# DLRM tower with a CIN layer in raw Bass: gathers split into three field blocks, weight preparation evacuated by one engine and interleaved with the first tile, the two CIN sums in separate PSUM banks

A Trainium2 kernel in raw Bass, reviewed for correctness before it was run.

## The reference

~~~python
import numpy as np
import jax
import jax.numpy as jnp
def _softmax(x, axis=-1):
    return jax.nn.softmax(x, axis=axis)
def _gelu(x):
    return jax.nn.gelu(x, approximate=True)
def _silu(x):
    return jax.nn.silu(x)
def _sigmoid(x):
    return jax.nn.sigmoid(x)
def _layernorm(x, axis=-1, eps=1e-05):
    m = jnp.mean(x, axis=axis, keepdims=True)
    v = jnp.var(x, axis=axis, keepdims=True)
    return (x - m) / jnp.sqrt(v + eps)
def _scatter_add(tgt, idx, src, axis=0):
    return tgt.at[idx].add(src)
def _segment_sum(src, seg, n):
    return jax.ops.segment_sum(src, seg, n)
kernel_name = 'mk_dlrm_tower_d1_rec_r8_4a34a4'
def setup_inputs(seed: int=0):
    np.random.seed(seed)
    _w = jnp.asarray
    def _rec_inputs():
        import jax
        import jax.numpy as jnp
        _tk = jax.random.key(seed)
        dense_ctx = jax.random.normal(jax.random.fold_in(_tk, 190), (512, 16), jnp.float32)
        ids = jnp.stack([jax.random.randint(jax.random.fold_in(_tk, 200 + f), (512,), 0, v, jnp.int32) for f, v in enumerate([1250, 1250, 125000, 1250, 125000, 12500, 125000, 125000, 12500, 1250, 1000, 1250, 12500, 1250, 1000, 1250, 1000, 1250, 1000, 12500, 1000, 1000, 1000, 1250, 1000, 12500])], axis=1)
        tbl_0 = 0.05 * jax.random.normal(jax.random.fold_in(_tk, 500 + 0), (1250, 32), jnp.float32)
        tbl_1 = 0.05 * jax.random.normal(jax.random.fold_in(_tk, 500 + 1), (1250, 32), jnp.float32)
        tbl_2 = 0.05 * jax.random.normal(jax.random.fold_in(_tk, 500 + 2), (125000, 32), jnp.float32)
        tbl_3 = 0.05 * jax.random.normal(jax.random.fold_in(_tk, 500 + 3), (1250, 32), jnp.float32)
        tbl_4 = 0.05 * jax.random.normal(jax.random.fold_in(_tk, 500 + 4), (125000, 32), jnp.float32)
        tbl_5 = 0.05 * jax.random.normal(jax.random.fold_in(_tk, 500 + 5), (12500, 32), jnp.float32)
        tbl_6 = 0.05 * jax.random.normal(jax.random.fold_in(_tk, 500 + 6), (125000, 32), jnp.float32)
        tbl_7 = 0.05 * jax.random.normal(jax.random.fold_in(_tk, 500 + 7), (125000, 32), jnp.float32)
        tbl_8 = 0.05 * jax.random.normal(jax.random.fold_in(_tk, 500 + 8), (12500, 32), jnp.float32)
        tbl_9 = 0.05 * jax.random.normal(jax.random.fold_in(_tk, 500 + 9), (1250, 32), jnp.float32)
        tbl_10 = 0.05 * jax.random.normal(jax.random.fold_in(_tk, 500 + 10), (1000, 32), jnp.float32)
        tbl_11 = 0.05 * jax.random.normal(jax.random.fold_in(_tk, 500 + 11), (1250, 32), jnp.float32)
        tbl_12 = 0.05 * jax.random.normal(jax.random.fold_in(_tk, 500 + 12), (12500, 32), jnp.float32)
        tbl_13 = 0.05 * jax.random.normal(jax.random.fold_in(_tk, 500 + 13), (1250, 32), jnp.float32)
        tbl_14 = 0.05 * jax.random.normal(jax.random.fold_in(_tk, 500 + 14), (1000, 32), jnp.float32)
        tbl_15 = 0.05 * jax.random.normal(jax.random.fold_in(_tk, 500 + 15), (1250, 32), jnp.float32)
        tbl_16 = 0.05 * jax.random.normal(jax.random.fold_in(_tk, 500 + 16), (1000, 32), jnp.float32)
        tbl_17 = 0.05 * jax.random.normal(jax.random.fold_in(_tk, 500 + 17), (1250, 32), jnp.float32)
        tbl_18 = 0.05 * jax.random.normal(jax.random.fold_in(_tk, 500 + 18), (1000, 32), jnp.float32)
        tbl_19 = 0.05 * jax.random.normal(jax.random.fold_in(_tk, 500 + 19), (12500, 32), jnp.float32)
        tbl_20 = 0.05 * jax.random.normal(jax.random.fold_in(_tk, 500 + 20), (1000, 32), jnp.float32)
        tbl_21 = 0.05 * jax.random.normal(jax.random.fold_in(_tk, 500 + 21), (1000, 32), jnp.float32)
        tbl_22 = 0.05 * jax.random.normal(jax.random.fold_in(_tk, 500 + 22), (1000, 32), jnp.float32)
        tbl_23 = 0.05 * jax.random.normal(jax.random.fold_in(_tk, 500 + 23), (1250, 32), jnp.float32)
        tbl_24 = 0.05 * jax.random.normal(jax.random.fold_in(_tk, 500 + 24), (1000, 32), jnp.float32)
        tbl_25 = 0.05 * jax.random.normal(jax.random.fold_in(_tk, 500 + 25), (12500, 32), jnp.float32)
        _rk = jax.random.fold_in(_tk, 7)
        W_top1 = 0.0606339 * jax.random.normal(jax.random.fold_in(_tk, 801), (272, 512), jnp.float32)
        W_top2 = 0.0441942 * jax.random.normal(jax.random.fold_in(_tk, 802), (512, 256), jnp.float32)
        W_top3 = 0.0625 * jax.random.normal(jax.random.fold_in(_tk, 803), (256, 1), jnp.float32)
        b_top1 = jnp.zeros((512,), jnp.float32)
        b_top2 = jnp.zeros((256,), jnp.float32)
        return (dense_ctx, ids, tbl_0, tbl_1, tbl_2, tbl_3, tbl_4, tbl_5, tbl_6, tbl_7, tbl_8, tbl_9, tbl_10, tbl_11, tbl_12, tbl_13, tbl_14, tbl_15, tbl_16, tbl_17, tbl_18, tbl_19, tbl_20, tbl_21, tbl_22, tbl_23, tbl_24, tbl_25, W_top1, b_top1, W_top2, b_top2, W_top3)
    dense_ctx, ids, tbl_0, tbl_1, tbl_2, tbl_3, tbl_4, tbl_5, tbl_6, tbl_7, tbl_8, tbl_9, tbl_10, tbl_11, tbl_12, tbl_13, tbl_14, tbl_15, tbl_16, tbl_17, tbl_18, tbl_19, tbl_20, tbl_21, tbl_22, tbl_23, tbl_24, tbl_25, W_top1, b_top1, W_top2, b_top2, W_top3 = _rec_inputs()
    def _L0_rec_setup():
        import jax, jax.numpy as jnp
        import numpy as np
        M_FIELDS = 26
        H1 = 128
        H2 = 128
        BATCH = 256
        EMB_K = 32
        def _cin_layer(x_prev, x0, W, b):
            return jnp.einsum('bik,bjk,hij->bhk', x_prev, x0, W) + b[None, :, None]
        key = jax.random.key(seed)
        k0, k1, k2, k3, k4 = jax.random.split(key, 5)
        inputs = jax.random.normal(k0, (BATCH, M_FIELDS, EMB_K), dtype=jnp.float32)
        W1 = jax.random.normal(k1, (H1, M_FIELDS, M_FIELDS), dtype=jnp.float32) * 0.05
        b1 = jax.random.normal(k2, (H1,), dtype=jnp.float32) * 0.05
        W2 = jax.random.normal(k3, (H2, H1, M_FIELDS), dtype=jnp.float32) * 0.05
        b2 = jax.random.normal(k4, (H2,), dtype=jnp.float32) * 0.05
        return {'inputs': inputs, 'W1': W1, 'b1': b1, 'W2': W2, 'b2': b2}
    _L0_rec_all = _L0_rec_setup()
    _L0_rec_in = {k: v for k, v in _L0_rec_all.items() if k in ('W1', 'b1', 'W2', 'b2')}
    del _L0_rec_all
    return {'dense_ctx': dense_ctx, 'ids': ids, 'tbl_0': tbl_0, 'tbl_1': tbl_1, 'tbl_2': tbl_2, 'tbl_3': tbl_3, 'tbl_4': tbl_4, 'tbl_5': tbl_5, 'tbl_6': tbl_6, 'tbl_7': tbl_7, 'tbl_8': tbl_8, 'tbl_9': tbl_9, 'tbl_10': tbl_10, 'tbl_11': tbl_11, 'tbl_12': tbl_12, 'tbl_13': tbl_13, 'tbl_14': tbl_14, 'tbl_15': tbl_15, 'tbl_16': tbl_16, 'tbl_17': tbl_17, 'tbl_18': tbl_18, 'tbl_19': tbl_19, 'tbl_20': tbl_20, 'tbl_21': tbl_21, 'tbl_22': tbl_22, 'tbl_23': tbl_23, 'tbl_24': tbl_24, 'tbl_25': tbl_25, 'W_top1': W_top1, 'b_top1': b_top1, 'W_top2': W_top2, 'b_top2': b_top2, 'W_top3': W_top3, 'L0_rec_W1': _L0_rec_in['W1'], 'L0_rec_b1': _L0_rec_in['b1'], 'L0_rec_W2': _L0_rec_in['W2'], 'L0_rec_b2': _L0_rec_in['b2']}
def reference(dense_ctx, ids, tbl_0, tbl_1, tbl_2, tbl_3, tbl_4, tbl_5, tbl_6, tbl_7, tbl_8, tbl_9, tbl_10, tbl_11, tbl_12, tbl_13, tbl_14, tbl_15, tbl_16, tbl_17, tbl_18, tbl_19, tbl_20, tbl_21, tbl_22, tbl_23, tbl_24, tbl_25, W_top1, b_top1, W_top2, b_top2, W_top3, L0_rec_W1, L0_rec_b1, L0_rec_W2, L0_rec_b2):
    import jax
    import jax.numpy as jnp
    def _L0_rec_ref(inputs, W1, b1, W2, b2):
        import jax, jax.numpy as jnp
        import numpy as np
        M_FIELDS = 26
        H1 = 128
        H2 = 128
        BATCH = 256
        EMB_K = 32
        def _cin_layer(x_prev, x0, W, b):
            return jnp.einsum('bik,bjk,hij->bhk', x_prev, x0, W) + b[None, :, None]
        x1 = _cin_layer(inputs, inputs, W1, b1)
        x2 = _cin_layer(x1, inputs, W2, b2)
        res = jnp.concatenate([x1, x2], axis=1)
        return jnp.sum(res, axis=-1)
    e = jnp.stack([tbl_0[ids[:, 0]], tbl_1[ids[:, 1]], tbl_2[ids[:, 2]], tbl_3[ids[:, 3]], tbl_4[ids[:, 4]], tbl_5[ids[:, 5]], tbl_6[ids[:, 6]], tbl_7[ids[:, 7]], tbl_8[ids[:, 8]], tbl_9[ids[:, 9]], tbl_10[ids[:, 10]], tbl_11[ids[:, 11]], tbl_12[ids[:, 12]], tbl_13[ids[:, 13]], tbl_14[ids[:, 14]], tbl_15[ids[:, 15]], tbl_16[ids[:, 16]], tbl_17[ids[:, 17]], tbl_18[ids[:, 18]], tbl_19[ids[:, 19]], tbl_20[ids[:, 20]], tbl_21[ids[:, 21]], tbl_22[ids[:, 22]], tbl_23[ids[:, 23]], tbl_24[ids[:, 24]], tbl_25[ids[:, 25]]], axis=1)
    z = _L0_rec_ref(e, L0_rec_W1, L0_rec_b1, L0_rec_W2, L0_rec_b2)
    z = z.reshape(z.shape[0], -1)
    h = jnp.concatenate([z, dense_ctx], axis=1)
    h = jnp.maximum(h @ W_top1 + b_top1, 0.0)
    h = jnp.maximum(h @ W_top2 + b_top2, 0.0)
    y = h @ W_top3
    return y
_drawn_inputs = setup_inputs
def setup_inputs(seed=0):
    import zlib
    import numpy as np
    out = dict(_drawn_inputs(seed))
    spreads = {'b_top1': (0.0, 2.0), 'b_top2': (0.0, 0.8)}
    factors = {'tbl_0': 8.0,
     'tbl_1': 8.0,
     'tbl_2': 8.0,
     'tbl_3': 8.0,
     'tbl_4': 8.0,
     'tbl_5': 8.0,
     'tbl_6': 8.0,
     'tbl_7': 8.0,
     'tbl_8': 8.0,
     'tbl_9': 8.0,
     'tbl_10': 8.0,
     'tbl_11': 8.0,
     'tbl_12': 8.0,
     'tbl_13': 8.0,
     'tbl_14': 8.0,
     'tbl_15': 8.0,
     'tbl_16': 8.0,
     'tbl_17': 8.0,
     'tbl_18': 8.0,
     'tbl_19': 8.0,
     'tbl_20': 8.0,
     'tbl_21': 7.76,
     'tbl_22': 8.0,
     'tbl_23': 8.0,
     'tbl_24': 8.0,
     'tbl_25': 8.0,
     'L0_rec_W1': 8.0,
     'L0_rec_W2': 4.232,
     'dense_ctx': 6.13}
    for name, (base, spread) in spreads.items():
        noise = np.random.default_rng([zlib.crc32(name.encode()), seed]).standard_normal(out[name].shape)
        drawn = base * np.exp(spread * noise) if base else spread * noise
        out[name] = jnp.asarray(drawn.astype(out[name].dtype))
    for name, factor in factors.items():
        out[name] = (out[name] * factor).astype(out[name].dtype)
    return out
~~~

## The kernel before

This version passed the check below.

~~~python
from contextlib import ExitStack
import concourse.bass as bass
from concourse import mybir
ACT = mybir.ActivationFunctionType
ALU = mybir.AluOpType
F32 = mybir.dt.float32
I32 = mybir.dt.int32
P = 128
Q = 32
G = P // Q
def build(nc, dense, ids, tables, W_top1, b_top1, W_top2, b_top2, W_top3, W1, b1, W2, b2, out):
    BATCH, F = ids.shape
    E = tables[0].shape[1]
    H = W1.shape[0]
    ND = dense.shape[0]
    N1, N2 = W_top1.shape[1], W_top2.shape[1]
    M1, M2 = N1 // P, N2 // P
    TILES = BATCH // P
    assert E == Q and H == P and F == 26 and W_top1.shape[0] == 2 * H + ND
    NA, NC = 9, 8
    NAB = 2 * NA
    assert NAB + NC == F
    def tri(n):
        return n * (n + 1) // 2
    TA = tri(NA)
    XR = 2 * TA + tri(NC) + 1
    ONE = XR - 1
    AB = NA * NA
    YR = AB + NAB
    CAB = XR
    CPC = CAB + AB
    PAIRS = CPC + NAB * NC
    J = F + 1
    JY = NC + 1
    JXS, JYS = 32, 25
    NX, NY = G * JXS, G * JYS
    XG, YG = 4, 4
    XU, YU = Q // XG, Q // YG
    U1 = F
    with ExitStack() as ctx:
        def sb(name, shape, dt=F32):
            return ctx.enter_context(nc.sbuf_tensor(name, shape, dt))
        def sem(name):
            return ctx.enter_context(nc.semaphore(name))
        bank = [ctx.enter_context(nc.psum_tensor(f"bank{i}", [P, 512], F32)) for i in range(8)]
        ZB, H1A, H1B = 5, 6, 7
        ident = sb("ident", [P, P])
        ids_sb = sb("ids_sb", [P, TILES, F], I32)
        gathered = sb("gathered", [P, 2, F, E])
        xk = sb("xk", [P, 2, F, Q])
        DW = (G - 1) * J + JXS
        xdiag = [sb(f"xdiag{i}", [P, DW, Q]) for i in range(2)]
        prodx = [sb(f"prodx{i}", [P, XR, Q]) for i in range(2)]
        prody = [sb(f"prody{i}", [P, YR, Q]) for i in range(2)]
        tx = sb("tx", [P, J, P])
        ty = sb("ty", [P, JY, P])
        w1raw = sb("w1raw", [P, F, F])
        w1both = sb("w1both", [P, F, F])
        w1s = sb("w1s", [P, PAIRS])
        cw = sb("cw", [P, F, PAIRS])
        w1p = sb("w1p", [P, NC, YR])
        cx = sb("cx", [P, F, P])
        cy = sb("cy", [P, NC, P])
        zwx = sb("zwx", [P, P])
        zwab = sb("zwab", [P, P])
        zwp = sb("zwp", [P, NC, P])
        wt1 = sb("wt1", [P, 2, N1])
        wt1d = sb("wt1d", [ND, N1])
        wt2 = sb("wt2", [P, M1, N2])
        wt3 = sb("wt3", [P, M2])
        bt1 = sb("bt1", [P, M1])
        bt2 = sb("bt2", [P, M2])
        b2s = sb("b2s", [P, 2])
        dense_t = sb("dense_t", [ND, TILES, P])
        zs = sb("zs", [P, 2, P])
        h1s = sb("h1s", [P, M1, P])
        h2s = sb("h2s", [P, M2, P])
        ys = sb("ys", [1, TILES, G, Q])
        w2t = tx
        def at(t, off, *dims, rows=P, row0=0):
            width = 1
            for n in t.shape[1:]:
                width *= n
            return bass.AP(t, row0 * width + off, [[width, rows]] + [list(d) for d in dims])
        ids_loaded = sem("ids_loaded")
        w1_loaded = sem("w1_loaded")
        w2_loaded = [sem(f"w2_loaded{i}") for i in range(2)]
        dense_loaded = sem("dense_loaded")
        tower_loaded = sem("tower_loaded")
        ident_zero = sem("ident_zero")
        ident_ready = sem("ident_ready")
        ab_gathered = [sem(f"ab_gathered{i}") for i in range(2)]
        c_gathered = [sem(f"c_gathered{i}") for i in range(2)]
        x_transposed = sem("x_transposed")
        w1_step = sem("w1_step")
        w1_ready = sem("w1_ready")
        w1p_ready = sem("w1p_ready")
        b2_scaled = sem("b2_scaled")
        consts_ready = sem("consts_ready")
        prep_filled = sem("prep_filled")
        prep_out = [sem("prep_out_act"), sem("prep_out_dve")]
        orders_added = sem("orders_added")
        diag_ready = sem("diag_ready")
        prod_ready = sem("prod_ready")
        x_filled = sem("x_filled")
        y_filled = sem("y_filled")
        x_out = sem("x_out")
        y_out = sem("y_out")
        z_done = sem("z_done")
        z_out = sem("z_out")
        h1_done = sem("h1_done")
        h1_act = sem("h1_act")
        h1_dve = sem("h1_dve")
        h2_done = sem("h2_done")
        h2_act = sem("h2_act")
        h2_dve = sem("h2_dve")
        y_done = sem("y_done")
        tile_out = sem("tile_out")
        stored = sem("stored")
        late = [([w1s[:, 0:XR]], zwx[0:XR, :], XR), ([w1s[:, CAB:CAB + AB]], zwab[0:AB, :], AB)]
        for j0 in range(0, NC, 4):
            late.append(([w1p[:, j0 + i, :] for i in range(4)], zwp[0:YR, j0:j0 + 4, :], YR))
        W1_ONLY = len(late)
        for j0 in range(0, F, 4):
            n = min(4, F - j0)
            late.append(([at(cw, (j0 + i) * PAIRS, (1, XR)) for i in range(n)], cx[0:XR, j0:j0 + n, :], XR))
        for j0 in range(0, NC, 4):
            late.append(([at(cw, (NAB + j0 + i) * PAIRS + CAB, (1, AB)) for i in range(4)],
                         cy[0:AB, j0:j0 + 4, :], AB))
        U = U1 + len(late)
        def prep_bank(u):
            return bank[u % 8] if u < U1 else bank[5 + (u - U1) % 3]
        def by_dve(u):
            return u % 2 if u >= U1 + W1_ONLY else 0
        def emptied(eng, u):
            who = by_dve(u)
            eng.wait_ge(prep_out[who], sum(by_dve(v) == who for v in range(u + 1)))
        def empty_prep(eng, copy, who, lo, hi):
            for u in range(lo, hi):
                if by_dve(u) != who:
                    continue
                b = prep_bank(u)
                eng.wait_ge(prep_filled, u + 1)
                if u < U1:
                    c = copy(cw[:, u, :], b[:, 0:PAIRS])
                else:
                    src, dst, rows = late[u - U1]
                    n = len(src)
                    if n > 1:
                        c = copy(dst, b[0:rows, 0:n * P].rearrange("r (n h) -> r n h", n=n))
                    else:
                        c = copy(dst, b[0:rows, 0:P])
                c.then_inc(prep_out[who], 1)
        block = ctx.enter_context(nc.Block())
        @block.sync
        def _(sp):
            sp.dma_start(ids_sb[:, :, :], ids.rearrange("(t p) f -> p t f", p=P)).then_inc(ids_loaded, 16)
            sp.dma_start(w1raw[:, :, :], W1).then_inc(w1_loaded, 16)
            sp.dma_start(w1s[:, ONE:ONE + 1], b1.rearrange("(p o) -> p o", o=1)).then_inc(w1_loaded, 16)
            for n, c in enumerate((slice(0, NA), slice(NA, F))):
                sp.dma_start(w2t[:, c, :], W2[:, c, :]).then_inc(w2_loaded[n], 16)
            sp.dma_start(dense_t[:, :, :], dense).then_inc(dense_loaded, 16)
            sp.dma_start(wt1[:, :, :], W_top1[0:2 * H, :].rearrange("(c p) n -> p c n", p=P)).then_inc(tower_loaded, 16)
            sp.dma_start(wt1d[:, :], W_top1[2 * H:2 * H + ND, :]).then_inc(tower_loaded, 16)
            sp.dma_start(wt2[:, :, :], W_top2.rearrange("(p m) n -> p m n", m=M1)).then_inc(tower_loaded, 16)
            sp.dma_start(wt3[:, :], W_top3.rearrange("(p m) o -> p (m o)", m=M2)).then_inc(tower_loaded, 16)
            sp.dma_start(bt1[:, :], b_top1.rearrange("(p m) -> p m", m=M1)).then_inc(tower_loaded, 16)
            sp.dma_start(bt2[:, :], b_top2.rearrange("(p m) -> p m", m=M2)).then_inc(tower_loaded, 16)
            sp.dma_start(b2s[:, 0:1], b2.rearrange("(p o) -> p o", o=1)).then_inc(tower_loaded, 16)
            sp.wait_ge(tile_out, TILES)
            sp.dma_start(out.rearrange("(a n) o -> a (n o)", a=1),
                         ys[:, :, :, :].rearrange("a t g s -> a (t g s)")).then_inc(stored, 16)
            sp.wait_ge(stored, 16)
        @block.gpsimd
        def _(pool):
            nc.gpsimd.memset(ident[:, :], 0.0).then_inc(ident_zero, 1)
            pool.wait_ge(ident_zero, 1)
            nc.gpsimd.affine_select(out=ident[:, :], in_=ident[:, :], compare_op=ALU.not_equal, fill=1.0,
                                    base=0, pattern=[[-1, P]], channel_multiplier=1).then_inc(ident_ready, 1)
            pool.wait_ge(ids_loaded, 16)
            for t in range(TILES):
                for f in range(F):
                    if t >= 2 and f == 0:
                        pool.wait_ge(x_transposed, 2 * (t - 2) + 1)
                    if t >= 2 and f == NAB:
                        pool.wait_ge(x_transposed, 2 * (t - 2) + 2)
                    done = ab_gathered[t % 2] if f < NAB else c_gathered[t % 2]
                    pool.indirect_dma_start(gathered[:, t % 2, f, :], None, tables[f],
                                            bass.IndirectOffsetOnAxis(ids_sb[:, t, f:f + 1], axis=0)
                                            ).then_inc(done, 16)
        @block.tensor
        def _(pe):
            def weight_transposes(lo, hi):
                for v in range(lo, hi):
                    srcs, _, rows = late[v]
                    u = U1 + v
                    if v >= 3:
                        emptied(pe, u - 3)
                    for n, src in enumerate(srcs):
                        last = nc.tensor.transpose(prep_bank(u)[0:rows, n * P:(n + 1) * P], src, ident[:, :])
                    last.then_inc(prep_filled, 1)
            pe.wait_ge(w1_ready, 1)
            for c in range(F):
                if c in (0, NA):
                    pe.wait_ge(w2_loaded[c // NA], 16)
                if c >= 8:
                    emptied(pe, c - 8)
                nc.tensor.matmul(prep_bank(c)[:, 0:PAIRS], w2t[:, c, :], w1s[:, :],
                                 start=True, stop=True).then_inc(prep_filled, 1)
            emptied(pe, U1 - 1)
            pe.wait_ge(ident_ready, 1)
            pe.wait_ge(w1p_ready, 1)
            weight_transposes(0, W1_ONLY)
            def moments(t, lo, hi):
                d, px, py = xdiag[t % 2], prodx[t % 2], prody[t % 2]
                pe.wait_ge(diag_ready, t + 1)
                pe.wait_ge(prod_ready, t + 1)
                for s in range(lo, hi):
                    if s % XG == 0:
                        nx = XU * t + s // XG
                        if nx >= 3:
                            pe.wait_ge(x_out, nx - 2)
                    if s % YG == 0:
                        ny = YU * t + s // YG
                        if ny >= 2:
                            pe.wait_ge(y_out, ny - 1)
                    mx = nc.tensor.matmul(bank[nx % 3][0:XR, (s % XG) * NX:(s % XG + 1) * NX],
                                          at(px, s, (Q, XR)), at(d, s, (J * Q, G), (Q, JXS)),
                                          start=True, stop=True)
                    if s % XG == XG - 1:
                        mx.then_inc(x_filled, 1)
                    my = nc.tensor.matmul(bank[3 + ny % 2][0:YR, (s % YG) * NY:(s % YG + 1) * NY],
                                          at(py, s, (Q, YR)), at(d, (J - JYS) * Q + s, (J * Q, G), (Q, JYS)),
                                          start=True, stop=True)
                    if s % YG == YG - 1:
                        my.then_inc(y_filled, 1)
            def cin(t):
                pe.wait_ge(x_out, XU * (t + 1))
                pe.wait_ge(y_out, YU * (t + 1))
                if t:
                    pe.wait_ge(z_out, t)
                z = bank[ZB]
                terms = [(zwx[0:XR, :], tx[0:XR, F, :]), (zwab[0:AB, :], ty[0:AB, NC, :])]
                terms += [(zwp[0:YR, c, :], ty[0:YR, c, :]) for c in range(NC)]
                for n, (w, m) in enumerate(terms):
                    nc.tensor.matmul(z[:, 0:P], w, m, start=(n == 0), stop=(n == len(terms) - 1))
                terms = [(cx[0:XR, j, :], tx[0:XR, j, :]) for j in range(F)]
                terms += [(cy[0:AB, c, :], ty[0:AB, c, :]) for c in range(NC)]
                for n, (w, m) in enumerate(terms):
                    last = nc.tensor.matmul(z[:, P:2 * P], w, m, start=(n == 0), stop=(n == len(terms) - 1))
                last.then_inc(z_done, 1)
            def tower1(t):
                if t == 0:
                    pe.wait_ge(tower_loaded, 16 * 7)
                    pe.wait_ge(dense_loaded, 16)
                pe.wait_ge(z_out, t + 1)
                if t:
                    pe.wait_ge(tile_out, t)
                    pe.wait_ge(h2_dve, t)
                for m in range(M1):
                    h = bank[H1A if m < M1 // 2 else H1B][:, (m % 2) * P:(m % 2 + 1) * P]
                    for c in range(2):
                        nc.tensor.matmul(h, at(wt1, c * N1 + m, (M1, P)), zs[:, c, :], start=(c == 0), stop=False)
                    last = nc.tensor.matmul(h, at(wt1d, m, (M1, P), rows=ND),
                                            dense_t[:, t, :],
                                            start=False, stop=True)
                    if m % 2:
                        last.then_inc(h1_done, 1)
            def tower2(t):
                pe.wait_ge(h1_act, t + 1)
                pe.wait_ge(h1_dve, t + 1)
                for m in range(M2):
                    h = bank[H1A if m == 0 else H1B][:, 2 * P:3 * P]
                    for c in range(M1):
                        last = nc.tensor.matmul(h, at(wt2, c * N2 + m, (M2, P)), h1s[:, c, :],
                                                start=(c == 0), stop=(c == M1 - 1))
                    last.then_inc(h2_done, 1)
            def tower3(t):
                pe.wait_ge(h2_act, t + 1)
                pe.wait_ge(h2_dve, t + 1)
                for c in range(M2):
                    last = nc.tensor.matmul(bank[H1A][0:1, 3 * P:4 * P], wt3[:, c:c + 1], h2s[:, c, :],
                                            start=(c == 0), stop=(c == M2 - 1))
                last.then_inc(y_done, 1)
            moments(0, 0, Q)
            pe.wait_ge(orders_added, 4)
            weight_transposes(W1_ONLY, U - U1)
            emptied(pe, U - 2)
            emptied(pe, U - 1)
            cin(0)
            for t in range(1, TILES):
                moments(t, 0, Q // 4)
                tower1(t - 1)
                moments(t, Q // 4, Q)
                tower2(t - 1)
                cin(t)
                tower3(t - 1)
            for stage in (tower1, tower2, tower3):
                stage(TILES - 1)
        @block.scalar
        def _(act):
            def diagonal(t):
                d, x = xdiag[t % 2], xk[:, t % 2, :, :]
                if t >= 2:
                    act.wait_ge(y_filled, YU * (t - 1))
                elif t == 0:
                    act.wait_ge(consts_ready, 1)
                act.wait_ge(x_transposed, 2 * t + 2)
                for g in range(G):
                    last = nc.scalar.copy(d[g * Q:(g + 1) * Q, g * J + NAB:g * J + F, :],
                                          x[g * Q:(g + 1) * Q, NAB:F, :])
                last.then_inc(diag_ready, 1)
            def sums(t, lo, hi):
                for u in range(lo, hi):
                    n = XU * t + u
                    act.wait_ge(x_filled, n + 1)
                    if t and u == 0:
                        act.wait_ge(z_done, t)
                    nc.scalar.copy(
                        tx[0:XR, :, u * XG * G:(u + 1) * XG * G].rearrange("r j (s g) -> r s g j", s=XG),
                        bank[n % 3][0:XR, :].rearrange("r (s g j) -> r s g j", s=XG, g=G)[:, :, :, 0:J]
                    ).then_inc(x_out, 1)
                    act.wait_ge(y_filled, n + 1)
                    nc.scalar.copy(
                        ty[0:YR, :, u * YG * G:(u + 1) * YG * G].rearrange("r j (s g) -> r s g j", s=YG),
                        bank[3 + n % 2][0:YR, 0:YG * NY].rearrange("r (s g j) -> r s g j", s=YG, g=G)
                        [:, :, :, JYS - JY:JYS]
                    ).then_inc(y_out, 1)
            def z_rows(t):
                if t == 0:
                    act.wait_ge(b2_scaled, 1)
                act.wait_ge(z_done, t + 1)
                nc.scalar.copy(zs[:, 0, :], bank[ZB][:, 0:P])
                nc.scalar.activation(zs[:, 1, :], bank[ZB][:, P:2 * P], ACT.Identity,
                                     bias=b2s[:, 1:2]).then_inc(z_out, 1)
            def hidden1(t):
                act.wait_ge(h1_done, 2 * t + 1)
                for m in range(M1 // 2):
                    last = nc.scalar.activation(h1s[:, m, :], bank[H1A][:, m * P:(m + 1) * P], ACT.Relu,
                                                bias=bt1[:, m:m + 1])
                last.then_inc(h1_act, 1)
            def hidden2(t):
                act.wait_ge(h2_done, 2 * t + 1)
                nc.scalar.activation(h2s[:, 0, :], bank[H1A][:, 2 * P:3 * P], ACT.Relu,
                                     bias=bt2[:, 0:1]).then_inc(h2_act, 1)
            def result(t):
                act.wait_ge(y_done, t + 1)
                nc.scalar.copy(ys[:, t, :, :], bank[H1A][0:1, 3 * P:4 * P].rearrange("a (s g) -> a g s", g=G)
                               ).then_inc(tile_out, 1)
            empty_prep(act, nc.scalar.copy, 0, 0, U1 + W1_ONLY)
            diagonal(0)
            sums(0, 0, XU)
            empty_prep(act, nc.scalar.copy, 0, U1 + W1_ONLY, U)
            for t in range(1, TILES):
                diagonal(t)
                z_rows(t - 1)
                sums(t, 0, XU // 4)
                hidden1(t - 1)
                sums(t, XU // 4, XU)
                hidden2(t - 1)
                result(t - 1)
            for stage in (z_rows, hidden1, hidden2, result):
                stage(TILES - 1)
        @block.vector
        def _(dve):
            nc.vector.memset(xdiag[0][:, :, :], 0.0)
            nc.vector.memset(w1p[:, :, :], 0.0).then_inc(w1_step, 1)
            dve.wait_ge(w1_loaded, 32)
            nc.vector.tensor_tensor(w1both[:, :, :], w1raw[:, :, :], w1raw[:, :, :].rearrange("h p q -> h q p"),
                                    ALU.add).then_inc(w1_step, 1)
            dve.wait_ge(w1_step, 2)
            nc.vector.tensor_copy(at(w1both, 0, (F + 1, F)), at(w1raw, 0, (F + 1, F))).then_inc(w1_step, 1)
            dve.wait_ge(w1_step, 3)
            for q in range(NA):
                nc.vector.tensor_copy(at(w1s, tri(q), (TA, 2), (1, q + 1)),
                                      at(w1both, q * F, (NA * (F + 1), 2), (1, q + 1)))
            for q in range(NC):
                nc.vector.tensor_copy(at(w1s, 2 * TA + tri(q), (1, q + 1)),
                                      at(w1both, (NAB + q) * F + NAB, (1, q + 1)))
            nc.vector.tensor_copy(at(w1s, CAB, (NA, NA), (1, NA)), at(w1both, NA, (F, NA), (1, NA)))
            nc.vector.tensor_copy(at(w1s, CPC, (NC, NAB), (1, NC)),
                                  at(w1both, NAB, (F, NAB), (1, NC))).then_inc(w1_ready, 1)
            nc.vector.tensor_copy(at(w1p, AB, (YR, NC), (1, NAB)),
                                  at(w1both, NAB, (1, NC), (F, NAB))).then_inc(w1p_ready, 1)
            nc.vector.memset(xdiag[1][:, :, :], 0.0).then_inc(w1_step, 1)
            dve.wait_ge(w1_step, 4)
            for i in range(2):
                nc.vector.memset(prodx[i][:, ONE, :], 1.0)
                for g in range(G):
                    last = nc.vector.memset(xdiag[i][g * Q:(g + 1) * Q, g * J + F, :], 1.0)
            last.then_inc(consts_ready, 1)
            dve.wait_ge(tower_loaded, 16 * 7)
            nc.vector.tensor_scalar(b2s[:, 1:2], b2s[:, 0:1], float(E), None, ALU.mult).then_inc(b2_scaled, 1)
            def add_orders(step):
                second = step % 2
                if step == 0:
                    emptied(dve, U1 - 1)
                if step == 2:
                    dve.wait_ge(orders_added, 2)
                def add(dst, src, dims_dst, dims_src):
                    d = at(cw, dst, *dims_dst)
                    return nc.vector.tensor_tensor(d, d, at(cw, src, *dims_src), ALU.add)
                other_q = step < 2
                for q in range(NA):
                    n = q + 1 if other_q else q
                    if not n:
                        continue
                    if not second:
                        pa = (q * PAIRS + CAB, (NA, n)) if other_q else (CAB + NA * q, (PAIRS, n))
                        add(NA * PAIRS + tri(q), pa[0], ((PAIRS, NA), (1, n)), ((1, NA), pa[1]))
                        pb = ((NA + q) * PAIRS + CAB, (1, n)) if other_q else (NA * PAIRS + CAB + q, (PAIRS, n))
                        last = add(TA + tri(q), pb[0], ((PAIRS, NA), (1, n)), ((NA, NA), pb[1]))
                    else:
                        off, st = (q * PAIRS + CPC, NC) if other_q else (CPC + NC * q, PAIRS)
                        last = add(NAB * PAIRS + tri(q), off, ((TA, 2), (PAIRS, NC), (1, n)),
                                   ((NA * PAIRS + NA * NC, 2), (1, NC), (st, n)))
                if second:
                    for q in range(NC):
                        n = q + 1 if other_q else q
                        if n:
                            off, st = (((NAB + q) * PAIRS + CPC, 1) if other_q else (NAB * PAIRS + CPC + q, PAIRS))
                            last = add(2 * TA + tri(q), off, ((PAIRS, NAB), (1, n)), ((NC, NAB), (st, n)))
                else:
                    if other_q:
                        last = add(NAB * PAIRS + CAB, NA * PAIRS + CPC, ((NA, NA), (1, NA), (PAIRS, NC)),
                                   ((NC, NA), (PAIRS, NA), (1, NC)))
                    else:
                        last = add(NAB * PAIRS + CAB, CPC + NA * NC, ((NA, NA), (1, NA), (PAIRS, NC)),
                                   ((PAIRS, NA), (NC, NA), (1, NC)))
                last.then_inc(orders_added, 1)
            def products(t):
                b = t % 2
                x, px, py = xk, prodx[b], prody[b]
                x0 = b * F * Q
                dve.wait_ge(ab_gathered[b], 16 * NAB * (t // 2 + 1))
                if t >= 2:
                    dve.wait_ge(diag_ready, t - 1)
                nc.vector.transpose(at(x, x0, (1, NAB * Q)), at(gathered, x0, (1, NAB * Q))
                                    ).then_inc(x_transposed, 1)
                dve.wait_ge(x_transposed, 2 * t + 1)
                if t >= 2:
                    dve.wait_ge(y_filled, YU * (t - 1))
                for g in range(G):
                    nc.vector.tensor_copy(xdiag[b][g * Q:(g + 1) * Q, g * J:g * J + NAB, :],
                                          xk[g * Q:(g + 1) * Q, b, 0:NAB, :])
                nc.vector.tensor_copy(py[:, AB:YR, :], xk[:, b, 0:NAB, :])
                for q in range(NA):
                    nc.vector.tensor_tensor(at(px, tri(q) * Q, (TA * Q, 2), (Q, q + 1), (1, Q)),
                                            at(x, x0, (NA * Q, 2), (Q, q + 1), (1, Q)),
                                            at(x, x0 + q * Q, (NA * Q, 2), (0, q + 1), (1, Q)), ALU.mult)
                nc.vector.tensor_tensor(at(py, 0, (NA * Q, NA), (Q, NA), (1, Q)),
                                        at(x, x0, (Q, NA), (0, NA), (1, Q)),
                                        at(x, x0 + NA * Q, (0, NA), (Q, NA), (1, Q)), ALU.mult)
                xc = x0 + NAB * Q
                dve.wait_ge(c_gathered[b], 16 * NC * (t // 2 + 1))
                nc.vector.transpose(at(x, xc, (1, NC * Q)), at(gathered, xc, (1, NC * Q))
                                    ).then_inc(x_transposed, 1)
                dve.wait_ge(x_transposed, 2 * t + 2)
                for q in range(NC):
                    last = nc.vector.tensor_tensor(at(px, (2 * TA + tri(q)) * Q, (Q, q + 1), (1, Q)),
                                                   at(x, xc, (Q, q + 1), (1, Q)),
                                                   at(x, xc + q * Q, (0, q + 1), (1, Q)), ALU.mult)
                last.then_inc(prod_ready, 1)
            def hidden1(t):
                dve.wait_ge(h1_done, 2 * t + 2)
                for m in range(M1 // 2, M1):
                    last = nc.vector.tensor_scalar(h1s[:, m, :], bank[H1B][:, (m % 2) * P:(m % 2 + 1) * P],
                                                   bt1[:, m:m + 1], 0.0, ALU.add, ALU.max)
                last.then_inc(h1_dve, 1)
            def hidden2(t):
                dve.wait_ge(h2_done, 2 * t + 2)
                nc.vector.tensor_scalar(h2s[:, 1, :], bank[H1B][:, 2 * P:3 * P], bt2[:, 1:2], 0.0,
                                        ALU.add, ALU.max).then_inc(h2_dve, 1)
            products(0)
            for n in range(4):
                add_orders(n)
            empty_prep(dve, nc.vector.tensor_copy, 1, U1 + W1_ONLY, U)
            for t in range(1, TILES):
                products(t)
                hidden1(t - 1)
                hidden2(t - 1)
            hidden1(TILES - 1)
            hidden2(TILES - 1)
_INS = (["dense_ctx", "ids"] + [f"tbl_{f}" for f in range(26)] +
        ["W_top1", "b_top1", "W_top2", "b_top2", "W_top3", "L0_rec_W1", "L0_rec_b1", "L0_rec_W2", "L0_rec_b2"])
def kernel(**inputs):
    import numpy as _np
    import concourse.bacc as _bacc
    from concourse import mybir as _mybir
    from concourse.bass_utils import run_bass_kernel_spmd as _run
    nc = _bacc.Bacc("TRN2", target_bir_lowering=False, num_devices=1)
    arrays, aps = {}, {}
    for name in _INS:
        a = _np.asarray(inputs[name])
        if name == "L0_rec_W2":
            a = a.transpose(1, 2, 0)
        if name == "dense_ctx":
            a = a.reshape(-1, 4, 32, a.shape[1]).transpose(3, 0, 2, 1).reshape(a.shape[1], -1, 128)
        a = _np.ascontiguousarray(a)
        arrays[f"in_{name}"] = a
        aps[name] = nc.dram_tensor(f"in_{name}", a.shape, _mybir.dt.from_np(a.dtype), kind="ExternalInput").ap()
    out = nc.dram_tensor("out_y", (inputs["ids"].shape[0], 1), _mybir.dt.float32, kind="ExternalOutput").ap()
    build(nc, aps["dense_ctx"], aps["ids"], [aps[f"tbl_{f}"] for f in range(26)], aps["W_top1"], aps["b_top1"],
          aps["W_top2"], aps["b_top2"], aps["W_top3"], aps["L0_rec_W1"], aps["L0_rec_b1"], aps["L0_rec_W2"],
          aps["L0_rec_b2"], out)
    r = _run(nc, [arrays], core_ids=[0])
    return r.results[0]["out_y"]
~~~

## The change

The change shortens the start-up and the per-tile critical path. Gathers, 32x32 transposes and products work in three field blocks of 9, 9 and 8, so work on a block starts once its rows have landed. ScalarE now builds the whole block diagonal, copies the linear rows of `prody`, and evacuates every preparation bank. VectorE reorders the coefficient folds so that the first two need only the first 18 fields. The last four weight transposes are spread between quarters of tile 0's moments, and the first CIN sum gets its own bank so that it can be read while the second is still accumulating.

~~~diff
--- before.py
+++ after.py
@@ -88,18 +88,17 @@
         dense_loaded = sem("dense_loaded")
         tower_loaded = sem("tower_loaded")
         ident_zero = sem("ident_zero")
         ident_ready = sem("ident_ready")
-        ab_gathered = [sem(f"ab_gathered{i}") for i in range(2)]
-        c_gathered = [sem(f"c_gathered{i}") for i in range(2)]
+        gathered_in = [[sem(f"gathered_{blk}{i}") for i in range(2)] for blk in "abc"]
         x_transposed = sem("x_transposed")
         w1_step = sem("w1_step")
         w1_ready = sem("w1_ready")
         w1p_ready = sem("w1p_ready")
         b2_scaled = sem("b2_scaled")
         consts_ready = sem("consts_ready")
         prep_filled = sem("prep_filled")
-        prep_out = [sem("prep_out_act"), sem("prep_out_dve")]
+        prep_out = sem("prep_out")
         orders_added = sem("orders_added")
         diag_ready = sem("diag_ready")
         prod_ready = sem("prod_ready")
         x_filled = sem("x_filled")
@@ -129,29 +128,25 @@
                          cy[0:AB, j0:j0 + 4, :], AB))
         U = U1 + len(late)
         def prep_bank(u):
             return bank[u % 8] if u < U1 else bank[5 + (u - U1) % 3]
-        def by_dve(u):
-            return u % 2 if u >= U1 + W1_ONLY else 0
         def emptied(eng, u):
-            who = by_dve(u)
-            eng.wait_ge(prep_out[who], sum(by_dve(v) == who for v in range(u + 1)))
-        def empty_prep(eng, copy, who, lo, hi):
+            eng.wait_ge(prep_out, u + 1)
+        def empty_prep(act, lo, hi):
             for u in range(lo, hi):
-                if by_dve(u) != who:
-                    continue
                 b = prep_bank(u)
-                eng.wait_ge(prep_filled, u + 1)
+                act.wait_ge(prep_filled, u + 1)
                 if u < U1:
-                    c = copy(cw[:, u, :], b[:, 0:PAIRS])
+                    c = nc.scalar.copy(cw[:, u, :], b[:, 0:PAIRS])
                 else:
                     src, dst, rows = late[u - U1]
                     n = len(src)
                     if n > 1:
-                        c = copy(dst, b[0:rows, 0:n * P].rearrange("r (n h) -> r n h", n=n))
+                        c = nc.scalar.copy(dst, b[0:rows, 0:n * P].rearrange("r (n h) -> r n h", n=n))
                     else:
-                        c = copy(dst, b[0:rows, 0:P])
-                c.then_inc(prep_out[who], 1)
+                        c = nc.scalar.copy(dst, b[0:rows, 0:P])
+                c.then_inc(prep_out, 1)
+        BLOCKS = ((0, NA), (NA, NA), (NAB, NC))
         block = ctx.enter_context(nc.Block())
         @block.sync
         def _(sp):
             sp.dma_start(ids_sb[:, :, :], ids.rearrange("(t p) f -> p t f", p=P)).then_inc(ids_loaded, 16)
@@ -178,17 +173,15 @@
             nc.gpsimd.affine_select(out=ident[:, :], in_=ident[:, :], compare_op=ALU.not_equal, fill=1.0,
                                     base=0, pattern=[[-1, P]], channel_multiplier=1).then_inc(ident_ready, 1)
             pool.wait_ge(ids_loaded, 16)
             for t in range(TILES):
-                for f in range(F):
-                    if t >= 2 and f == 0:
-                        pool.wait_ge(x_transposed, 2 * (t - 2) + 1)
-                    if t >= 2 and f == NAB:
-                        pool.wait_ge(x_transposed, 2 * (t - 2) + 2)
-                    done = ab_gathered[t % 2] if f < NAB else c_gathered[t % 2]
-                    pool.indirect_dma_start(gathered[:, t % 2, f, :], None, tables[f],
-                                            bass.IndirectOffsetOnAxis(ids_sb[:, t, f:f + 1], axis=0)
-                                            ).then_inc(done, 16)
+                for n, (f0, fields) in enumerate(BLOCKS):
+                    if t >= 2:
+                        pool.wait_ge(x_transposed, 3 * (t - 2) + n + 1)
+                    for f in range(f0, f0 + fields):
+                        pool.indirect_dma_start(gathered[:, t % 2, f, :], None, tables[f],
+                                                bass.IndirectOffsetOnAxis(ids_sb[:, t, f:f + 1], axis=0)
+                                                ).then_inc(gathered_in[n][t % 2], 16)
         @block.tensor
         def _(pe):
             def weight_transposes(lo, hi):
                 for v in range(lo, hi):
@@ -212,10 +205,10 @@
             pe.wait_ge(w1p_ready, 1)
             weight_transposes(0, W1_ONLY)
             def moments(t, lo, hi):
                 d, px, py = xdiag[t % 2], prodx[t % 2], prody[t % 2]
-                pe.wait_ge(diag_ready, t + 1)
-                pe.wait_ge(prod_ready, t + 1)
+                pe.wait_ge(diag_ready, 3 * (t + 1))
+                pe.wait_ge(prod_ready, 3 * (t + 1))
                 for s in range(lo, hi):
                     if s % XG == 0:
                         nx = XU * t + s // XG
                         if nx >= 3:
@@ -237,24 +230,26 @@
             def cin(t):
                 pe.wait_ge(x_out, XU * (t + 1))
                 pe.wait_ge(y_out, YU * (t + 1))
                 if t:
-                    pe.wait_ge(z_out, t)
-                z = bank[ZB]
+                    pe.wait_ge(z_out, 2 * t)
+                    pe.wait_ge(h2_dve, t)
+                z1, z2 = bank[H1B][:, 3 * P:4 * P], bank[ZB][:, 0:P]
                 terms = [(zwx[0:XR, :], tx[0:XR, F, :]), (zwab[0:AB, :], ty[0:AB, NC, :])]
                 terms += [(zwp[0:YR, c, :], ty[0:YR, c, :]) for c in range(NC)]
                 for n, (w, m) in enumerate(terms):
-                    nc.tensor.matmul(z[:, 0:P], w, m, start=(n == 0), stop=(n == len(terms) - 1))
+                    last = nc.tensor.matmul(z1, w, m, start=(n == 0), stop=(n == len(terms) - 1))
+                last.then_inc(z_done, 1)
                 terms = [(cx[0:XR, j, :], tx[0:XR, j, :]) for j in range(F)]
                 terms += [(cy[0:AB, c, :], ty[0:AB, c, :]) for c in range(NC)]
                 for n, (w, m) in enumerate(terms):
-                    last = nc.tensor.matmul(z[:, P:2 * P], w, m, start=(n == 0), stop=(n == len(terms) - 1))
+                    last = nc.tensor.matmul(z2, w, m, start=(n == 0), stop=(n == len(terms) - 1))
                 last.then_inc(z_done, 1)
             def tower1(t):
                 if t == 0:
                     pe.wait_ge(tower_loaded, 16 * 7)
                     pe.wait_ge(dense_loaded, 16)
-                pe.wait_ge(z_out, t + 1)
+                pe.wait_ge(z_out, 2 * (t + 1))
                 if t:
                     pe.wait_ge(tile_out, t)
                     pe.wait_ge(h2_dve, t)
                 for m in range(M1):
@@ -281,42 +276,47 @@
                 for c in range(M2):
                     last = nc.tensor.matmul(bank[H1A][0:1, 3 * P:4 * P], wt3[:, c:c + 1], h2s[:, c, :],
                                             start=(c == 0), stop=(c == M2 - 1))
                 last.then_inc(y_done, 1)
-            moments(0, 0, Q)
             pe.wait_ge(orders_added, 4)
-            weight_transposes(W1_ONLY, U - U1)
-            emptied(pe, U - 2)
+            weight_transposes(W1_ONLY, U - U1 - 4)
+            for n in range(4):
+                moments(0, n * Q // 4, (n + 1) * Q // 4)
+                weight_transposes(U - U1 - 4 + n, U - U1 - 3 + n)
             emptied(pe, U - 1)
             cin(0)
             for t in range(1, TILES):
                 moments(t, 0, Q // 4)
                 tower1(t - 1)
-                moments(t, Q // 4, Q)
+                moments(t, Q // 4, Q // 2)
                 tower2(t - 1)
+                moments(t, Q // 2, Q)
+                tower3(t - 1)
                 cin(t)
-                tower3(t - 1)
             for stage in (tower1, tower2, tower3):
                 stage(TILES - 1)
         @block.scalar
         def _(act):
-            def diagonal(t):
+            def diagonal(t, n):
                 d, x = xdiag[t % 2], xk[:, t % 2, :, :]
-                if t >= 2:
+                f0, fields = BLOCKS[n]
+                if t == 0 and n == 0:
+                    act.wait_ge(consts_ready, 1)
+                if t >= 2 and n == 0:
                     act.wait_ge(y_filled, YU * (t - 1))
-                elif t == 0:
-                    act.wait_ge(consts_ready, 1)
-                act.wait_ge(x_transposed, 2 * t + 2)
+                act.wait_ge(x_transposed, 3 * t + n + 1)
+                if f0 < NAB:
+                    nc.scalar.copy(prody[t % 2][:, AB + f0:AB + f0 + fields, :], x[:, f0:f0 + fields, :])
                 for g in range(G):
-                    last = nc.scalar.copy(d[g * Q:(g + 1) * Q, g * J + NAB:g * J + F, :],
-                                          x[g * Q:(g + 1) * Q, NAB:F, :])
+                    last = nc.scalar.copy(d[g * Q:(g + 1) * Q, g * J + f0:g * J + f0 + fields, :],
+                                          x[g * Q:(g + 1) * Q, f0:f0 + fields, :])
                 last.then_inc(diag_ready, 1)
             def sums(t, lo, hi):
                 for u in range(lo, hi):
                     n = XU * t + u
                     act.wait_ge(x_filled, n + 1)
                     if t and u == 0:
-                        act.wait_ge(z_done, t)
+                        act.wait_ge(z_done, 2 * t)
                     nc.scalar.copy(
                         tx[0:XR, :, u * XG * G:(u + 1) * XG * G].rearrange("r j (s g) -> r s g j", s=XG),
                         bank[n % 3][0:XR, :].rearrange("r (s g j) -> r s g j", s=XG, g=G)[:, :, :, 0:J]
                     ).then_inc(x_out, 1)
@@ -328,11 +328,12 @@
                     ).then_inc(y_out, 1)
             def z_rows(t):
                 if t == 0:
                     act.wait_ge(b2_scaled, 1)
-                act.wait_ge(z_done, t + 1)
-                nc.scalar.copy(zs[:, 0, :], bank[ZB][:, 0:P])
-                nc.scalar.activation(zs[:, 1, :], bank[ZB][:, P:2 * P], ACT.Identity,
+                act.wait_ge(z_done, 2 * t + 1)
+                nc.scalar.copy(zs[:, 0, :], bank[H1B][:, 3 * P:4 * P]).then_inc(z_out, 1)
+                act.wait_ge(z_done, 2 * t + 2)
+                nc.scalar.activation(zs[:, 1, :], bank[ZB][:, 0:P], ACT.Identity,
                                      bias=b2s[:, 1:2]).then_inc(z_out, 1)
             def hidden1(t):
                 act.wait_ge(h1_done, 2 * t + 1)
                 for m in range(M1 // 2):
@@ -346,32 +347,36 @@
             def result(t):
                 act.wait_ge(y_done, t + 1)
                 nc.scalar.copy(ys[:, t, :, :], bank[H1A][0:1, 3 * P:4 * P].rearrange("a (s g) -> a g s", g=G)
                                ).then_inc(tile_out, 1)
-            empty_prep(act, nc.scalar.copy, 0, 0, U1 + W1_ONLY)
-            diagonal(0)
-            sums(0, 0, XU)
-            empty_prep(act, nc.scalar.copy, 0, U1 + W1_ONLY, U)
+            empty_prep(act, 0, U1 + W1_ONLY)
+            diagonal(0, 0)
+            diagonal(0, 1)
+            empty_prep(act, U1 + W1_ONLY, U - 4)
+            diagonal(0, 2)
+            for n in range(4):
+                sums(0, n * XU // 4, (n + 1) * XU // 4)
+                empty_prep(act, U - 4 + n, U - 3 + n)
             for t in range(1, TILES):
-                diagonal(t)
+                for n in range(len(BLOCKS)):
+                    diagonal(t, n)
                 z_rows(t - 1)
                 sums(t, 0, XU // 4)
                 hidden1(t - 1)
-                sums(t, XU // 4, XU)
+                sums(t, XU // 4, XU // 2)
                 hidden2(t - 1)
+                sums(t, XU // 2, XU)
                 result(t - 1)
             for stage in (z_rows, hidden1, hidden2, result):
                 stage(TILES - 1)
         @block.vector
         def _(dve):
-            nc.vector.memset(xdiag[0][:, :, :], 0.0)
-            nc.vector.memset(w1p[:, :, :], 0.0).then_inc(w1_step, 1)
             dve.wait_ge(w1_loaded, 32)
             nc.vector.tensor_tensor(w1both[:, :, :], w1raw[:, :, :], w1raw[:, :, :].rearrange("h p q -> h q p"),
                                     ALU.add).then_inc(w1_step, 1)
+            dve.wait_ge(w1_step, 1)
+            nc.vector.tensor_copy(at(w1both, 0, (F + 1, F)), at(w1raw, 0, (F + 1, F))).then_inc(w1_step, 1)
             dve.wait_ge(w1_step, 2)
-            nc.vector.tensor_copy(at(w1both, 0, (F + 1, F)), at(w1raw, 0, (F + 1, F))).then_inc(w1_step, 1)
-            dve.wait_ge(w1_step, 3)
             for q in range(NA):
                 nc.vector.tensor_copy(at(w1s, tri(q), (TA, 2), (1, q + 1)),
                                       at(w1both, q * F, (NA * (F + 1), 2), (1, q + 1)))
             for q in range(NC):
@@ -379,10 +384,13 @@
                                       at(w1both, (NAB + q) * F + NAB, (1, q + 1)))
             nc.vector.tensor_copy(at(w1s, CAB, (NA, NA), (1, NA)), at(w1both, NA, (F, NA), (1, NA)))
             nc.vector.tensor_copy(at(w1s, CPC, (NC, NAB), (1, NC)),
                                   at(w1both, NAB, (F, NAB), (1, NC))).then_inc(w1_ready, 1)
+            nc.vector.memset(w1p[:, :, :], 0.0).then_inc(w1_step, 1)
+            dve.wait_ge(w1_step, 3)
             nc.vector.tensor_copy(at(w1p, AB, (YR, NC), (1, NAB)),
                                   at(w1both, NAB, (1, NC), (F, NAB))).then_inc(w1p_ready, 1)
+            nc.vector.memset(xdiag[0][:, :, :], 0.0)
             nc.vector.memset(xdiag[1][:, :, :], 0.0).then_inc(w1_step, 1)
             dve.wait_ge(w1_step, 4)
             for i in range(2):
                 nc.vector.memset(prodx[i][:, ONE, :], 1.0)
@@ -391,17 +399,17 @@
             last.then_inc(consts_ready, 1)
             dve.wait_ge(tower_loaded, 16 * 7)
             nc.vector.tensor_scalar(b2s[:, 1:2], b2s[:, 0:1], float(E), None, ALU.mult).then_inc(b2_scaled, 1)
             def add_orders(step):
-                second = step % 2
-                if step == 0:
-                    emptied(dve, U1 - 1)
-                if step == 2:
-                    dve.wait_ge(orders_added, 2)
+                second = step >= 2
+                other_q = step % 2 == 0
+                if other_q:
+                    emptied(dve, F - 1 if second else NAB - 1)
+                else:
+                    dve.wait_ge(orders_added, step)
                 def add(dst, src, dims_dst, dims_src):
                     d = at(cw, dst, *dims_dst)
                     return nc.vector.tensor_tensor(d, d, at(cw, src, *dims_src), ALU.add)
-                other_q = step < 2
                 for q in range(NA):
                     n = q + 1 if other_q else q
                     if not n:
                         continue
@@ -419,48 +427,39 @@
                         n = q + 1 if other_q else q
                         if n:
                             off, st = (((NAB + q) * PAIRS + CPC, 1) if other_q else (NAB * PAIRS + CPC + q, PAIRS))
                             last = add(2 * TA + tri(q), off, ((PAIRS, NAB), (1, n)), ((NC, NAB), (st, n)))
-                else:
                     if other_q:
                         last = add(NAB * PAIRS + CAB, NA * PAIRS + CPC, ((NA, NA), (1, NA), (PAIRS, NC)),
                                    ((NC, NA), (PAIRS, NA), (1, NC)))
                     else:
                         last = add(NAB * PAIRS + CAB, CPC + NA * NC, ((NA, NA), (1, NA), (PAIRS, NC)),
                                    ((PAIRS, NA), (NC, NA), (1, NC)))
                 last.then_inc(orders_added, 1)
-            def products(t):
+            def transposed(t, n):
                 b = t % 2
-                x, px, py = xk, prodx[b], prody[b]
-                x0 = b * F * Q
-                dve.wait_ge(ab_gathered[b], 16 * NAB * (t // 2 + 1))
+                f0, fields = BLOCKS[n]
+                dve.wait_ge(gathered_in[n][b], 16 * fields * (t // 2 + 1))
                 if t >= 2:
-                    dve.wait_ge(diag_ready, t - 1)
-                nc.vector.transpose(at(x, x0, (1, NAB * Q)), at(gathered, x0, (1, NAB * Q))
+                    dve.wait_ge(diag_ready, 3 * (t - 2) + n + 1)
+                x0 = (b * F + f0) * Q
+                nc.vector.transpose(at(xk, x0, (1, fields * Q)), at(gathered, x0, (1, fields * Q))
                                     ).then_inc(x_transposed, 1)
-                dve.wait_ge(x_transposed, 2 * t + 1)
+            def products(t, n):
+                b = t % 2
+                f0, fields = BLOCKS[n]
+                x0 = (b * F + f0) * Q
+                dve.wait_ge(x_transposed, 3 * t + n + 1)
                 if t >= 2:
                     dve.wait_ge(y_filled, YU * (t - 1))
-                for g in range(G):
-                    nc.vector.tensor_copy(xdiag[b][g * Q:(g + 1) * Q, g * J:g * J + NAB, :],
-                                          xk[g * Q:(g + 1) * Q, b, 0:NAB, :])
-                nc.vector.tensor_copy(py[:, AB:YR, :], xk[:, b, 0:NAB, :])
-                for q in range(NA):
-                    nc.vector.tensor_tensor(at(px, tri(q) * Q, (TA * Q, 2), (Q, q + 1), (1, Q)),
-                                            at(x, x0, (NA * Q, 2), (Q, q + 1), (1, Q)),
-                                            at(x, x0 + q * Q, (NA * Q, 2), (0, q + 1), (1, Q)), ALU.mult)
-                nc.vector.tensor_tensor(at(py, 0, (NA * Q, NA), (Q, NA), (1, Q)),
-                                        at(x, x0, (Q, NA), (0, NA), (1, Q)),
-                                        at(x, x0 + NA * Q, (0, NA), (Q, NA), (1, Q)), ALU.mult)
-                xc = x0 + NAB * Q
-                dve.wait_ge(c_gathered[b], 16 * NC * (t // 2 + 1))
-                nc.vector.transpose(at(x, xc, (1, NC * Q)), at(gathered, xc, (1, NC * Q))
-                                    ).then_inc(x_transposed, 1)
-                dve.wait_ge(x_transposed, 2 * t + 2)
-                for q in range(NC):
-                    last = nc.vector.tensor_tensor(at(px, (2 * TA + tri(q)) * Q, (Q, q + 1), (1, Q)),
-                                                   at(x, xc, (Q, q + 1), (1, Q)),
-                                                   at(x, xc + q * Q, (0, q + 1), (1, Q)), ALU.mult)
+                for q in range(fields):
+                    last = nc.vector.tensor_tensor(at(prodx[b], (TA * n + tri(q)) * Q, (Q, q + 1), (1, Q)),
+                                                   at(xk, x0, (Q, q + 1), (1, Q)),
+                                                   at(xk, x0 + q * Q, (0, q + 1), (1, Q)), ALU.mult)
+                if n == 1:
+                    last = nc.vector.tensor_tensor(at(prody[b], 0, (NA * Q, NA), (Q, NA), (1, Q)),
+                                                   at(xk, x0 - NA * Q, (Q, NA), (0, NA), (1, Q)),
+                                                   at(xk, x0, (0, NA), (Q, NA), (1, Q)), ALU.mult)
                 last.then_inc(prod_ready, 1)
             def hidden1(t):
                 dve.wait_ge(h1_done, 2 * t + 2)
                 for m in range(M1 // 2, M1):
@@ -470,14 +469,22 @@
             def hidden2(t):
                 dve.wait_ge(h2_done, 2 * t + 2)
                 nc.vector.tensor_scalar(h2s[:, 1, :], bank[H1B][:, 2 * P:3 * P], bt2[:, 1:2], 0.0,
                                         ALU.add, ALU.max).then_inc(h2_dve, 1)
-            products(0)
-            for n in range(4):
-                add_orders(n)
-            empty_prep(dve, nc.vector.tensor_copy, 1, U1 + W1_ONLY, U)
+            transposed(0, 0)
+            products(0, 0)
+            add_orders(0)
+            add_orders(1)
+            add_orders(2)
+            transposed(0, 1)
+            add_orders(3)
+            products(0, 1)
+            transposed(0, 2)
+            products(0, 2)
             for t in range(1, TILES):
-                products(t)
+                for n in range(len(BLOCKS)):
+                    transposed(t, n)
+                    products(t, n)
                 hidden1(t - 1)
                 hidden2(t - 1)
             hidden1(TILES - 1)
             hidden2(TILES - 1)
~~~

## The check

The check is the build for the chip, then a run in the instruction-level simulator with its race detector on. The run must end, and the outputs must be finite and agree with the reference within bounds. The ways it can end:

A. it passes
B. a data race: two accesses to the same memory (SBUF, PSUM or DRAM) that nothing orders, a PSUM bank conflict among them
C. a semaphore race: a wait that different increments can meet, or an increment or clear that is not ordered with a wait and can change what the wait sees
D. deadlock or hang: instructions wait on each other for ever, whether the build finds the cycle, the simulator stops, or the run times out
E. NaN or inf turns up in an output or on the way
F. wrong values: finite, but they differ from the reference by more than the check allows
G. a read of memory that was never written or still holds another tile's data, or an access out of bounds
H. the build refuses the kernel: no space, an operand or instruction that the hardware rules do not allow, or a check of the builder such as low-precision accumulation
I. the chip stops the program with an error

## The review, before the run

Constants: TILES=4, XR=127, AB=81, YR=99, PAIRS=352, U1=26, 13 late units, U=39, XU=YU=8.

**Preparation counts.** `prep_out` now has one producer, ScalarE, working in unit order, so `wait_ge(prep_out, u + 1)` is exact.
- PE order is units 0–25, 26–29, 30–34, then 35, 36, 37, 38, each after a quarter of `moments(0)`.
- ScalarE order is 0–29, `diagonal(0,0)`, `diagonal(0,1)`, 30–34, `diagonal(0,2)`, then two `sums` units before each of 35–38. The two orders match.
- Late units use banks 5–7 and moments use banks 0–4. `emptied(pe, U - 1)` frees banks 5 and 7 before `cin(0)`.

**Start-up cycle.** PE waits `orders_added` 4. VectorE reaches it after `transposed(0,1)`, needing `prep_out` 18 and then 26. ScalarE supplies those before its first diagonal. `diagonal(0,1)` needs `x_transposed` 2, which follows `add_orders(2)`. No cycle.

**Coefficient folds, the place that deserves the least trust.**
- Steps 0 and 1 read the CAB columns of fields 0–17. They write the AA columns of fields 9–17 and the BB columns of fields 0–8, so `prep_out` ≥ 18 suffices.
- Besides the destinations that they update, steps 2 and 3 read only CPC columns, which no fold writes. They write AA, BB and CAB of fields 18–25 and CC of fields 0–17.
- The CAB fold moved under `if second:`, so its destination fields 18–25 are covered by `emptied(dve, F - 1)`.
- The pairs updating the same bytes are 0→1 and 2→3. They are ordered by `wait_ge(orders_added, step)` with 1 and 3. Step 2 is disjoint from step 1, so its missing wait is harmless.
- Each destination still receives the same additions in the same order.

**Block counts.** `x_transposed`, `diag_ready` and `prod_ready` each rise by 3 per tile.
- Every wait uses `3*t+n+1`, `3*(t-2)+n+1` or `3*(t+1)`, consistent with those rates.
- `gathered_in[n][b]` reaches `16*fields` per use. The second use is issued only after `x_transposed` shows that the first was consumed, so no wait can be met by the wrong increments.

**Buffers reused by parity.**
- `xk`: `transposed` waits for `diag_ready` from tile t-2. VectorE's own older reads are ordered by its intervening self-waits.
- `xdiag`, `prodx`, `prody`: both writers wait `y_filled >= YU*(t-1)`. The Y matmul is issued last, so this covers the X matmuls too.
- ScalarE's new rows `AB+f0` cover 81–98, disjoint from VectorE's 0–80. `consts_ready` orders the memsets before the first diagonal.
- `tx` aliases `w2t`: the 26 weight matmuls precede `x_filled`, and later tiles wait `z_done` 2t.

**Bank 7, now shared by z1, h1 and h2.**
- `cin(t)` waits `z_out` 2t and `h2_dve` t, so ScalarE's z read and both VectorE reads are finished.
- `tower1(t)` waits `z_out` 2(t+1), so z1 is out before bank 7 is written again. VectorE reads bank 7 only after that.
- `tower2` waits `h1_act` and `h1_dve`.
- By the Trainium skill's PSUM page, a starting matmul clears written-bits over the whole bank. No two accumulation groups here are open together, and earlier data has been read or merely stays in place.
- ScalarE reads z1 in bank 7 while PE fills z2 in bank 5, so there is no collision.

**Steady-state order.** `moments(t,8,16)` needs at most `x_out` 8t+1 and `y_out` 8t+2, both from `sums(t,0,2)`. `moments(t,16,32)` needs up to `x_out` 8t+5 and `y_out` 8t+6. ScalarE produces these after `hidden2(t-1)`, whose `tower2` PE has already issued. `tower3` precedes `cin(t)`, and `result` follows the last `sums`. No cycle. `zs`, `h1s` and `h2s` are rewritten only after a later PE stage that follows their readers.

**Initialisation.** `w1_step` is incremented 1, 2, 3, 4 against waits of 1, 2, 3, 4. `w1p` is zeroed before its copy, and both `xdiag` buffers are zeroed before the ones. `prodx` rows 0–125 plus ONE are all written.

**Shapes and resources.** The net cost is one more semaphore. The ScalarE partition slices already existed in this form.

Chances: A 91%, B 3%, C 1%, D 2%, E 0.5%, F 1.5%, G 0.5%, H 0.5%, I 0%.

Forecast: A.

## The result

The version passed the check.

## Which parts matter

Each of these was run through the same check:

- the change without its part at lines 359 to 385 (from `sums(t, XU // 4, XU)`) of the kernel before: passed the check

## Why

**Bank 7 with a new tenant.** The first CIN sum, z1, moved to `bank[H1B][:, 3 * P:4 * P]`, a bank that `tower1` and `tower2` also write.
- For t ≥ 1, `cin(t)` waits `z_out` 2t before any matmul, so ScalarE has read the previous z1 and z2.
- `h2_dve` t shows that VectorE has finished its last read of bank 7. In the loop, `tower3(t - 1)` now precedes `cin(t)` and waits for the same value, so the wait inside `cin` is a second guard.
- `tower1(t)` waits `z_out` 2(t+1), so z1 has been read before bank 7 is written again.
- VectorE reads bank 7 only after `h1_done` 2t+2 or `h2_done` 2t+2.

The Trainium skill's "PSUM — Partial Sum Buffer" says two engines may not touch one bank and quadrant at once. The early z1 increment lets ScalarE read z1 while PE builds z2, so the two sums need different banks. Keeping both sums in bank `ZB` with the split `z_done` would leave a ScalarE read beside a PE write in one bank (not run).

**Doubled counts.** `z_done` and `z_out` rise by two per tile. `z_rows` waits 2t+1 and 2t+2, `sums` waits 2t, `cin` waits 2t and `tower1` waits 2(t+1). Leaving `tower1` at t+1 would admit tile 0 after the z1 copy alone, with `zs[:, 1, :]` possibly not yet written (not run).

**Start-up order.** In code order ScalarE runs `empty_prep(act, 0, U1 + W1_ONLY)`, then `diagonal(0, 0)` and `diagonal(0, 1)`.
- VectorE runs `add_orders(2)` before `transposed(0, 1)`, and that fold waits `prep_out` 26.
- ScalarE has supplied 26 before it waits for `x_transposed` 2.
- PE then gets `orders_added` 4 and fills units 30–34. ScalarE empties them and runs `diagonal(0, 2)`, which gives the third `diag_ready` that `moments(0)` waits for; it also waits for VectorE's `prod_ready` 3.
- Units 35–38 alternate with quarters of `moments(0)` on PE, and with pairs of `sums` units on ScalarE, in the same order.

Placing `diagonal(0, 1)` before the first 26 units would close a cycle. ScalarE would wait for VectorE's transpose, VectorE for `prep_out` 26, and that count for ScalarE (not run).

**Coefficient folds.** Steps 0 and 1 read and write only fields 0–17, so `NAB - 1`, which waits for 18 emptied units, is enough. Steps 2 and 3 also touch fields 18–25 and start from `F - 1`, which waits for 26. The two pairs that update the same bytes are ordered by `dve.wait_ge(orders_added, step)` with values 1 and 3. The fold into the CAB columns of fields 18–25 moved under `if second:`. Left in step 0, it would have run with only 18 units assured (not run).

**Two writers of `prody` and `xdiag` readiness.** ScalarE now writes rows 81–98 of `prody` and VectorE writes rows 0–80. `moments` waits for 3(t+1) on both `diag_ready` and `prod_ready`. For t ≥ 2 both engines wait `y_filled` 8(t-1) before rewriting these buffers. `transposed` overwrites a block of `xk` only after `diag_ready` 3(t-2)+n+1, the matching block two tiles earlier.

**The partial run.** The change also passed without its part at lines 359 to 385. That part places `hidden2(t - 1)` between the second quarter and the second half of `sums`, and defers the `w1p` and `xdiag[0]` memsets. Neither is needed for a pass. With the older ScalarE order, PE's later moments depend on `x_out` and `y_out` but not on `h2_act`, so no cycle forms. Both numberings of `w1_step` meet their waits.

The evidence does not show which of the other waits are indispensable, nor whether the change is faster.

## On a chip

The pass shows values and ordering in the simulator; no run on a chip and no timing is shown. The Trainium skill's "VectorE: DVE Perf Modes" says that a VectorE read straight after a VectorE write can be stale on silicon without a semaphore. The code has self-waits such as `dve.wait_ge(x_transposed, 3 * t + n + 1)` for that, but only a chip run would confirm them.

## The review in hindsight

The forecast was right. The deciding step was to follow each semaphore whose rate changed (`prep_out`, `x_transposed`, `diag_ready`, `prod_ready`, `z_done`, `z_out`) to its waits, and then lay out the three engines' start-up orders side by side. The review did not name the two waits in `z_rows`, which are right. The bank 7 paragraph closed the most likely conflict by naming the wait before each rewrite.

One sentence was loose: "ScalarE produces these after `hidden2(t-1)`". For `moments(t,16,32)` the waits run from `x_out` 8t+2 to 8t+5 and from `y_out` 8t+3 to 8t+6. `sums(t, XU // 4, XU // 2)` already reaches 8t+4 before `hidden2`. Only the top values come after it. The conclusion stands, because PE issues `tower2(t-1)` before those moments.

The review also did not note that `cin`'s wait on `h2_dve` repeats the one in `tower3(t-1)`, which is harmless. It could have separated choices of schedule from ordering that correctness needs. The run without lines 359 to 385 shows that the position of `hidden2` among the `sums` belongs to the first kind.

## What to carry to other kernels

When an increment is split so that a consumer can start early, recount every wait on that semaphore. Also check that the early reader and the continuing writer use different PSUM banks, since a bank and quadrant shared by two engines at once is an error. When preparation work is interleaved with the first trip, write each engine's order out in full and look for a wait placed before the work that feeds it. A reordering within one engine can leave the check passing, as the partial run here showed; check which waits of other engines, and which buffer reuses, depend on the moved step.
